# A change to a kernel

A Trainium2 kernel in raw Bass. Each change is traced through the code before it is run; then its result is given, and at the end why.

## The inputs

From the reference program:

~~~python
kernel_name = 'mk_audio_tower_d1_tok_audfeat256_r4_011a84'
~~~

The reference program's inputs, by name, type and shape:

~~~text
x: float32 [8, 375, 64]
L0_tok_l_in_w: float32 [192, 64]
L0_tok_l_in_b: float32 [192]
L0_tok_l_out_w: float32 [64, 64]
L0_tok_l_out_b: float32 [64]
L0_tok_ln1_g: float32 [64]
L0_tok_ln1_b: float32 [64]
L0_tok_ff_w1: float32 [256, 64]
L0_tok_ff_b1: float32 [256]
L0_tok_ff_w2: float32 [64, 256]
L0_tok_ff_b2: float32 [64]
L0_tok_ln2_g: float32 [64]
L0_tok_ln2_b: float32 [64]
L0_tok_m_in_w: float32 [192, 64]
L0_tok_m_in_b: float32 [192]
L0_tok_m_out_w: float32 [64, 64]
L0_tok_m_out_b: float32 [64]
L0_attn_W_Q: float32 [64, 64]
L0_attn_W_K: float32 [64, 64]
L0_attn_W_V: float32 [64, 64]
L0_ffn_Wq_pk: float32 [64, 512]
L0_ffn_pk_keys: float32 [2, 64, 8, 32]
L0_ffn_Wq: float32 [64, 512]
L0_ffn_keys_table: float32 [32768, 64]
L0_ffn_values_table: float32 [32768, 64]
L0_ffn_Wo: float32 [512, 64]
~~~

## The kernel

This version passes the check below. Parts that the changes do not touch are left out, as marked.

~~~python
from contextlib import ExitStack
import concourse.bass as bass
from concourse import mybir
import numpy as np
ALU = mybir.AluOpType
ACT = mybir.ActivationFunctionType
AX = mybir.AxisListType
F32 = mybir.dt.float32
F32R = mybir.dt.float32r
F16 = mybir.dt.float16
BF16 = mybir.dt.bfloat16
B, L, D = 8, 375, 64
NPAIR = B // 2
KSIZE = 32
LOUT = L - KSIZE + 1
NF = L // 2 + 1
S = NF + 1
XCH = 3
XROWS = L // XCH
H = 8
# ... lines 21 to 23 left out
TT = ((0, 128), (128, 128), (256, 88))
NT = len(TT)
# ... lines 26 to 29 left out
NCH = NKEY * NKEY // 128
# ... lines 31 to 47 left out
NWT = _at
BIAS = {n: i for i, n in enumerate(("bq1", "bk1", "bv1", "bo1", "g1", "b1", "fb1a", "fb1b", "fb2", "g2", "b2",
                                    "bq2", "bk2", "bv2", "bo2"))}
NBIAS = len(BIAS)
def audio_tower(nc, consts, xrows, xcols, weights, biases, pkw, wq, wo, tables, out):
    with ExitStack() as ctx:
        def sb(name, shape, dt=F32):
            return ctx.enter_context(nc.sbuf_tensor(name, shape, dt))
# ... lines 56 to 64 stand in the diff
        def weight(name):
# ... lines 66 to 73 stand in the diff
        def sb(name, shape, dt=F32):
            return ctx.enter_context(nc.sbuf_tensor(name, shape, dt))
        def sem(name):
            return ctx.enter_context(nc.semaphore(name))
        xr = sb("xr", [XROWS, XCH, B * D])
        xT = sb("xT", [128, NPAIR, L])
# ... lines 80 to 90 left out
        P = sb("P", [95, 4, 4, S])
        Z = sb("Z", [95, 4, 4])
# ... lines 93 to 112 left out
        s_const, s_dft, s_sel, s_x, s_xT, s_w = sem("s_const"), sem("s_dft"), sem("s_sel"), sem("s_x"), sem("s_xT"), sem("s_w")
        dft_done, sq_done, power_done, amp_done = sem("dft_done"), sem("sq_done"), sem("power_done"), sem("amp_done")
        last_done, src_done = sem("last_done"), sem("src_done")
        qk_mm, v_mm, q_ready, k_ready, v_ready = sem("qk_mm"), sem("v_mm"), sem("q_ready"), sem("k_ready"), sem("v_ready")
        qz_ready, score_done, max_done, ebias_done = sem("qz_ready"), sem("score_done"), sem("max_done"), sem("ebias_done")
# ... lines 118 to 132 left out
        with nc.Block() as block:
# ... lines 134 to 147 left out
            def _(pool):
# ... lines 149 to 154 left out
                def feed_values(par, p):
                    for kt, (k0, kn) in enumerate(QT):
                        blocks = vz[0:kn, par, kt, :].rearrange("p (h x) -> p h x", h=H)
                        for b2 in range(2):
                            c0 = 64 * b2
# ... lines 160 to 183 left out
            def _(pe):
# ... lines 185 to 219 left out
                def turn_probabilities(k, t):
                    hf, n = t % 2, QT[t // 4][1]
                    pe.wait_ge(pn_ready, k + 1)
                    pe.wait_ge(pt0_ready, k + 1)
                    pe.wait_ge(pt1_ready, k + 1)
                    for j in range(4):
                        for kt, (k0, kn) in enumerate(QT):
                            mm = nc.tensor.transpose(ps[0:kn, 4 + kt, 95 * j:95 * j + n],
                                                     P[0:n, t % 4, j, k0:k0 + kn], const("eye")[0:n, 0:n])
                    mm.then_inc(ptr_done, 1)
                def values(k, par, t):
# ... lines 231 to 234 left out
                    for j in range(4):
                        for kt, (k0, kn) in enumerate(QT):
                            at = 128 * (4 * hf + j) + 64 * b2
# ... lines 238 to 273 left out
                for b2 in range(2):
                    for hf in range(2):
                        for g in range(2):
                            if b2 == 0 and hf == 0:
                                pe.wait_ge(ln_done, g + 1)
                            bank = (4 * b2 + 2 * hf + g + 4) % 8
# ... lines 280 to 318 left out
            def _(act):
# ... lines 320 to 340 left out
                def exponentials(t):
                    hf, n = t % 2, QT[t // 4][1]
                    for j in range(4):
                        a = nc.scalar.activation(P[0:n, t % 4, j, :], ps[0:n, 2 * hf + j // 2, (j % 2) * S:(j % 2 + 1) * S],
                                                 ACT.Exp, bias=ebias[0:n, hf, j:j + 1], scale=DH ** -0.5,
                                                 accum_out=Z[0:n, t % 4, j:j + 1])
# ... lines 347 to 350 left out
                with act.Fori(0, NPAIR) as p:
                    def copy_turned(t):
                        act.wait_ge(ptr_done, 8 * p + t + 1)
                        nc.scalar.activation(PT[:, t % 2, 1, :], ps[0:95, 5, 0:380], ACT.Copy).then_inc(pt1_ready, 1)
# ... lines 355 to 370 left out
                for k in range(8):
                    b2, hf, g = k // 4, (k // 2) % 2, k % 2
                    act.wait_ge(ff1_mm, k + 1)
                    nc.scalar.activation(hff[:, b2, hf, 2 * S * g:2 * S * (g + 1)], ps[:, (k + 4) % 8, 0:2 * S], ACT.Relu,
                                         bias=bias(("fb1a", "fb1b")[hf])).then_inc(relu_done, 1)
# ... lines 376 to 384 left out
                nc.scalar.activation(s2[:, :], ps[:, 7, 0:S], ACT.Exp, bias=m2[:, 1:2], scale=DH ** -0.5,
                                     accum_out=z2[:, 0:1]).then_inc(soft2, 1)
# ... lines 387 to 391 left out
            def _(dve):
# ... lines 393 to 433 left out
                with dve.Fori(0, NPAIR // 2) as pp:
                    for par in range(2):
                        p = pp * 2 + par
                        def copy_turned(t):
                            dve.wait_ge(ptr_done, 8 * p + t + 1)
                            V.tensor_copy(PT[:, t % 2, 0, :], ps[0:95, 4, 0:380]).then_inc(pt0_ready, 1)
# ... lines 440 to 516 left out
def retention(nc, ps, hT, x2T, epst, const, weight):
    with ExitStack() as ctx:
        def sb(name, shape, dt=F32):
            return ctx.enter_context(nc.sbuf_tensor(name, shape, dt))
        def sem(name):
            return ctx.enter_context(nc.semaphore(name))
# ... lines 523 to 538 left out
        with nc.Block() as block:
# ... lines 540 to 625 left out
            def _(dve):
# ... lines 627 to 642 left out
                def decay(b):
                    for t, (t0, n) in enumerate(TT):
                        dve.wait_ge(score_mm, NT * b + t + 1)
                        if b >= 2:
                            dve.wait_ge(ret_mm, b - 1)
                        V.tensor_tensor(dec[0:n, b % 2, t, 0:LOUT - t0], ps[0:n, 3 * (b % 2) + t, 0:LOUT - t0],
                                        const("decay")[0:n, 0:LOUT - t0], ALU.mult).then_inc(dec_ready, 1)
                def add(b):
                    rows = slice(64 * (b % 2), 64 * (b % 2) + 64)
                    dve.wait_ge(ret_mm, b + 1)
                    V.tensor_tensor(hT[rows, b // 2, :], hT[rows, b // 2, :], ps[rows, 6 + b % 2, 0:LOUT], ALU.add).then_inc(ret_done, 1)
# ... lines 654 to 659 left out
def product_key_attention(nc, ps, hT, x2T, const, pkw, wq, wo, tables, out):
    with ExitStack() as ctx:
        def sb(name, shape, dt=F32):
            return ctx.enter_context(nc.sbuf_tensor("k_" + name, shape, dt))
        def sem(name):
            return ctx.enter_context(nc.semaphore("k_" + name))
        NDC = NCH // 2
        WINDOW = (0, 2, 3, 1)
        STEPS = 6 + 6 + 6 + 2 + 1 + 3 + 3 + 3
        SPLIT = (1, 3)
        SPLITS = [d for d in range(NDC) if d % 4 in SPLIT]
        NSPLIT = len(SPLITS)
        NPART = 2 * NSPLIT // 8
        FIRST_ROW = (2, 6)
        RING, SPLIT_RING = 8, 4
        LEAD = 5
        MID0, MID1 = 6, 7
# ... lines 677 to 679 left out
        wqh = sb("wqh", [64, 2, D])
        wos = sb("wos", [64, H, D])
        pkw_sb = sb("pkw_sb", [DKEY, H, 128])
        pkw0 = const("dft")[0:DKEY, 0:128 * H].rearrange("p (h x) -> p h x", h=H)
        wf = sb("wf", [64, H + 1, 2, NKEY])
        sel = sb("sel", [128, 2, 8, 128], F16)
        eye16 = sb("eye16", [128, 128], F16)
# ... lines 687 to 693 stand in the diff
        cand = sb("cand", [128, NT, NCAND])
        rc = sb("rc", [128, NT, NCAND])
        fin = sb("fin", [128, NT, TOPK])
        small = sb("small", [128, 5, NT])
        MX, AM, LOW, DT, EDT = range(5)
        off = sb("off", [128, NT])
        ecs = sb("ecs", [128, NT, NCAND])
        zs = sb("zs", [128, NT])
        gain = sb("gain", [128, 2, NT])
# ... lines 703 to 710 left out
        vw = sb("vw", [128, NT, D])
        qT = sb("qT", [128, 2, LOUT])
        P = sb("P", [128, NT, LOUT])
        nmax = sb("nmax", [128, NT])
        zz = sb("zz", [128, NT])
        rz = sb("rz", [128, NT])
        PT = sb("PT", [128, NT, LOUT])
        s_tab, tab_high_ready, tab_low_ready = [sem("s_tab0"), sem("s_tab1")], sem("tab_high_ready"), sem("tab_low_ready")
        high_done, low_done = sem("high_done"), sem("low_done")
# ... lines 720 to 725 stand in the diff
        a_ready, clamped, low_step, high_ready, x_mm, x_ready = (
            sem("a_ready"), sem("clamped"), sem("low_step"), sem("high_ready"), sem("x_mm"), sem("x_ready"))
        log_mm, e_done, w_done, main_done = sem("log_mm"), sem("e_done"), sem("w_done"), sem("main_done")
        gains_mm, gains_ready, kv_ready, vw_mm, vw_ready, q_mm, qT_ready = (
            sem("gains_mm"), sem("gains_ready"), sem("kv_ready"), sem("vw_mm"), sem("vw_ready"), sem("q_mm"), sem("qT_ready"))
        s_mm, nmax_done, p_done, rz_ready, pn_ready, pt_mm, pt_ready, pt1_ready = (
            sem("s_mm"), sem("nmax_done"), sem("p_done"), sem("prz_ready"), sem("pn_ready"), sem("ppt_mm"),
            sem("ppt_ready"), sem("pt1_ready"))
        y_mm, y_done = sem("y_mm"), sem("y_done")
        AHEAD = {q_mm: 1, gain_ready: 1, main_done: 8, y_done: 1}
        def ahead(s):
            return AHEAD[s]
        def wait_alone(eng, s, value):
            eng.wait_ge(s, value)
            eng.sem_inc(passed, 1)
# ... lines 741 to 745 left out
        def part_of(t, slot, pair, half):
            if isinstance(pair, int):
                at = (2 * pair + half) * NPART
# ... lines 749 to 755 left out
        def score_area(t, pj):
            return ((4 + pj, 0), (4 + pj, 128), (MID1, 0))[t]
        def rounds(eng, body):
            with eng.Fori(0, H // 2) as hh:
                for slot in range(2):
                    body.head(hh, slot)
                    with eng.Fori(0, NPAIR) as pair:
                        for par in range(2):
                            g = hh * 8 + pair + 4 * slot
                            i = hh * 16 + pair * 2 + (8 * slot + par)
                            body.item(i, slot, par, g, pair)
        with nc.Block() as block:
            @block.sync
            def _(sync):
                def load(slot, head):
                    if isinstance(head, int):
                        t, q = tables[head], wq[:, head, :]
                    else:
                        t = tables[bass.ds(head, 1)].rearrange("a p c d -> p (a c) d")
                        q = wq[:, bass.ds(head, 1), :].rearrange("p a d -> p (a d)")
                    sync.dma_start(tab[:, slot, :, :], t).then_inc(s_tab[slot], 16)
                    sync.dma_start(wqh[:, slot, :], q).then_inc(s_tab[slot], 16)
                for s, n in AHEAD.items():
                    sync.sem_inc(s, n)
                sync.dma_start(const("dft")[0:DKEY, 0:128 * H], pkw[:, 0:128 * H]).then_inc(s_load, 16)
# ... lines 781 to 803 stand in the diff
                        pe.wait_ge(low_step, n + 1)
                        pe.wait_ge(sim_ready, n + 2)
                    else:
                        pe.wait_ge(x_ready, 2 * n + 1)
                    bank = ps[:, MID0, :].bitcast(F16)
                    for k in range(2):
                        for t, (t0, m) in enumerate(TT):
                            mm = tr_(bank[:, LOUT * k + t0:LOUT * k + t0 + m],
# ... lines 812 to 818 left out
                def table_sum(i, slot, par, d):
                    sums = ps[:, 4 + par, 0:LOUT]
                    if d not in SPLITS:
                        at = 8 * WINDOW[d // 4] + 2 * (d % 4)
                        pe.wait_ge(w_done, i * NDC + (d + 1))
# ... lines 824 to 826 left out
                    else:
                        q = split_at(d)
                        at = 2 * (WINDOW[d // 4] * len(SPLIT) + SPLIT.index(d % 4))
# ... lines 830 to 835 left out
                        for k in range(2):
                            mm = mm_(sums, tab_high[:, slot, at + k, :], W_low[:, q % SPLIT_RING, k, :], start=False,
                                     stop=(d == NDC - 1 and k == 1))
                    mm.then_inc(main_done, 1)
                def spread_gains(i, pj):
                    pe.wait_ge(y_done, i + ahead(y_done))
                    pe.wait_ge(gain_ready, i + ahead(gain_ready))
                    for t, (t0, m) in enumerate(TT):
                        mm = tr_(ps[:, MID1, t0:t0 + m], gain[0:m, pj, t:t + 1].to_broadcast([m, 128]), eye[0:m, 0:m])
# ... lines 845 to 851 stand in the diff
                    for t, (t0, m) in enumerate(TT):
                        mm = mm_(ps[0:m, MID1, 64 * t:64 * t + 64], kv[0:64, t0:t0 + m], rhs, start=True, stop=True)
                    mm.then_inc(vw_mm, 1)
                def attention_scores(i, pj, last=False):
                    if not last:
                        pe.wait_ge(qT_ready, i + 1)
                    wait_alone(pe, vw_ready, i + 1)
                    for t, (t0, m) in enumerate(TT):
                        keys = t0 + m
                        bank, c0 = score_area(t, pj)
                        mm_(ps[0:m, bank, c0:c0 + keys], qT[64:128, pj, t0:t0 + m], kv[64:128, 0:keys], start=True, stop=False)
# ... lines 863 to 869 stand in the diff
                            if t >= kt:
                                mm = tr_(ps[0:kn, bank, c0 + t0 - k0:c0 + t0 - k0 + m], P[0:m, t, k0:k0 + kn], eye[0:m, 0:m])
                    mm.then_inc(pt_mm, 1)
                def attention_output(i):
                    pe.wait_ge(pt_ready, i + 1)
                    pe.wait_ge(pt1_ready, i + 1)
                    for t, (t0, m) in enumerate(TT):
                        for kt, (k0, kn) in enumerate(TT[:t + 1]):
# ... lines 878 to 898 left out
                pe.wait_ge(y_ready0, NT)
# ... lines 900 to 902 left out
                pe.wait_ge(x_ready, 2)
# ... lines 904 to 908 left out
                class Body:
                    @staticmethod
                    def head(hh, slot):
                        wait_alone(pe, s_tab[slot], hh * 32 + 32)
                        wait_alone(pe, tab_low_ready, hh * 16 + (8 * slot + 8))
                    @staticmethod
                    def item(i, slot, par, g, pair):
                        nj = 1 - par
# ... lines 917 to 944 stand in the diff
                spread_gains(n, 1)
                project_values(n, H - 1)
                attention_scores(n, 1, last=True)
                turn_probabilities(n, 1)
                attention_output(n)
            @block.scalar
            def _(act):
                A = nc.scalar.activation
                def copy_similarities(n):
                    act.wait_ge(sim_mm, n + 1)
# ... lines 955 to 957 left out
                    A(sS[0:88, 2, :, :], ps[0:88, MID0, 256:384], ACT.Copy).then_inc(sim_ready, 1)
                def candidate_weights(n):
                    act.wait_ge(rel_ready, n + 1)
                    A(ecs[:, :, :], ecs[:, :, :], ACT.Exp)
                    act.wait_ge(thr_step, n * 4 + 3)
                    A(small[:, EDT, :], small[:, DT, :], ACT.Exp).then_inc(ecs_ready, 1)
                def high_part(n):
                    act.wait_ge(clamped, n * 2 + 2)
                    A(spl[:, :, :, 0, :], aS[:, :, :, :], ACT.Copy).then_inc(high_ready, 1)
                def copy_turned(n, par, r):
                    act.wait_ge(x_mm, n * 2 + (r + 1))
                    A(X[:, par, 2 * r:2 * r + 2, :], ps[:, MID0, :].bitcast(F16)[:, 0:2 * LOUT], ACT.Copy).then_inc(x_ready, 1)
                def exponentials(i, d):
                    act.wait_ge(main_done, i * NDC + (d - RING + 1 + ahead(main_done)))
                    act.wait_ge(log_mm, i * NDC + (d + 1))
                    A(W[:, d % RING, :, :], ps[:, 2 * (d % 2):2 * (d % 2) + 2, 0:LOUT], ACT.Exp).then_inc(e_done, 1)
                def weights_high(i, d):
                    act.wait_ge(main_done, i * NDC + (split_before(d, SPLIT_RING) + 1 + ahead(main_done)))
                    act.wait_ge(w_done, i * NDC + (d + 1))
                    A(W_high[:, split_at(d) % SPLIT_RING, :, :], W[:, d % RING, :, :], ACT.Copy).then_inc(high_done, 1)
                def table_high(slot, loads, pair, half):
                    act.wait_ge(s_tab[slot], loads * 32)
                    o, rows = part_of(tab_high, slot, pair, half), rows_of(slot, pair, half)
                    A(o, rows, ACT.Copy).then_inc(tab_high_ready, 1)
                def copy_gains(i):
                    act.wait_ge(gains_mm, i + 1)
                    A(gains[:, :], ps[:, MID1, 0:LOUT], ACT.Copy).then_inc(gains_ready, 1)
                def copy_projected_values(i):
                    act.wait_ge(vw_mm, i + 1)
                    A(vw[:, 0:2, :], ps[:, MID1, 0:128], ACT.Copy)
                    A(vw[0:88, 2, :], ps[0:88, MID1, 128:192], ACT.Copy).then_inc(vw_ready, 1)
# ... lines 989 to 1001 stand in the diff
                    A(PT[0:88, 2, 0:88], ps[0:88, MID1, LOUT:LOUT + 88], ACT.Copy).then_inc(pt_ready, 1)
                act.wait_ge(wf_mm, 1)
                A(wf[:, 0, :, :], ps[0:64, 0:2, 0:64], ACT.Copy).then_inc(wf_ready, 1)
                act.wait_ge(zeroed, 6)
                copy_similarities(0)
                for p in range(2):
                    act.wait_ge(wf_mm, p + 2)
                    A(wf[:, 1:H, p, :], ps[0:64, 2 + p, 64:512].rearrange("p (h k) -> p h k", h=H - 1), ACT.Copy).then_inc(wf_ready, 1)
                for t, (t0, m) in enumerate(TT):
                    act.wait_ge(y_mm0, t + 1)
                    A(y[0:m, :, t, :], ps[0:m, (0, 1, 4)[t], :].rearrange("p (b d) -> p b d", b=B), ACT.Copy).then_inc(y_ready0, 1)
# ... lines 1013 to 1022 left out
                for d in range(LEAD - 2):
                    if d in SPLITS:
                        weights_high(0, d)
                class Body:
                    @staticmethod
                    def head(hh, slot):
                        pass
                    @staticmethod
# ... lines 1031 to 1071 stand in the diff
                    act.dma_start(out[:, t0:t0 + m, :].rearrange("b t d -> t b d"), y[0:m, :, t, :]).then_inc(s_out, 16)
                act.wait_ge(s_out, 16 * NT)
            @block.gpsimd
            def _(pool):
                G = nc.gpsimd
                def centre(n, a, o):
                    G.tensor_tensor(aS[:, :, a:4:2, :], sS[:, :, a, :].rearrange("p t (u j) -> p t u j", u=2),
                                    o.to_broadcast([128, NT, 2, 32]), ALU.subtract).then_inc(a_ready, 1)
# ... lines 1080 to 1083 left out
                def relative_sums(n):
                    pool.wait_ge(top_step, n * STEPS + 24)
                    G.tensor_tensor(ecs[:, :, :], cand[:, :, :], fin[:, :, 0:1].to_broadcast([128, NT, NCAND]), ALU.subtract).then_inc(rel_ready, 1)
# ... lines 1087 to 1089 left out
                def low_part(n):
                    pool.wait_ge(high_ready, n + 1)
                    G.tensor_tensor(spl[:, :, :, 1, :], aS[:, :, :, :],
                                    spl[:, :, :, 0, :], ALU.subtract).then_inc(low_step, 1)
# ... lines 1094 to 1098 left out
                def table_low(slot, head, pair, half):
                    pool.wait_ge(tab_high_ready, head * 8 + (pair * 2 + (half + 1)))
                    G.tensor_tensor(part_of(tab_low, slot, pair, half), rows_of(slot, pair, half),
                                    part_of(tab_high, slot, pair, half).bitcast(F32), ALU.subtract).then_inc(tab_low_ready, 1)
# ... lines 1103 to 1110 left out
                class Body:
                    @staticmethod
                    def head(hh, slot):
                        pass
                    @staticmethod
                    def item(i, slot, par, g, pair):
                        for d in range(NDC):
                            if d == 1:
# ... lines 1119 to 1143 stand in the diff
                    else:
                        wait_alone(dve, sim_ready, n + 1)
                    for t, (t0, m) in enumerate(TT):
                        for p in range(2):
                            o = top[0:m, t, p, 8:16] if second else top[0:m, t, p, 0:8]
                            V.max(o, (rp if second else sS)[0:m, t, p, :]).then_inc(top_step, 1)
                def halves_drop(n, p):
                    wait_alone(dve, top_step, n * STEPS + 6)
                    for t, (t0, m) in enumerate(TT):
                        V.match_replace(rp[0:m, t, p, :], top[0:m, t, p, 0:8], sS[0:m, t, p, :], NEG).then_inc(top_step, 1)
                def candidates(n):
                    dve.wait_ge(top_step, n * STEPS + 18)
                    for r, c, lo, hi, k in ((0, 0, 0, 4, 16), (1, 64, 4, 16, 3)):
                        V.tensor_tensor(cand[:, :, c:c + (hi - lo) * k].rearrange("p t (a b) -> p t a b", b=k),
                                        top[:, :, 1, lo:hi, None].to_broadcast([128, NT, hi - lo, k]),
                                        top[:, :, 0, None, 0:k].to_broadcast([128, NT, hi - lo, k]), ALU.add).then_inc(top_step, 1)
# ... lines 1160 to 1162 left out
                def sums_max(n, second):
                    wait_alone(dve, top_step, n * STEPS + (27 if second else 21))
                    for t in range(NT):
                        o = fin[:, t, 8:16] if second else fin[:, t, 0:8]
                        V.max(o, (rc if second else cand)[:, t, :]).then_inc(top_step, 1)
# ... lines 1168 to 1171 left out
                def threshold(n):
                    dve.wait_ge(top_step, n * STEPS + STEPS)
                    mx = fin[:, :, 0]
                    V.scalar_tensor_tensor(small[:, LOW, :], small[:, AM, :], -DELTA, fin[:, :, 15], ALU.mult, ALU.add).then_inc(thr_step, 1)
                    dve.wait_ge(thr_step, n * 4 + 1)
                    V.scalar_tensor_tensor(small[:, MX, :], mx, -80.0, small[:, LOW, :], ALU.add, ALU.max).then_inc(thr_step, 1)
                    dve.wait_ge(thr_step, n * 4 + 2)
                    V.tensor_tensor(small[:, DT, :], small[:, MX, :], mx, ALU.subtract).then_inc(thr_step, 1)
                    V.tensor_tensor(off[:, :], small[:, MX, :], top[:, :, 1, 0], ALU.subtract).then_inc(thr_step, 1)
# ... lines 1181 to 1185 left out
                def softmax_sum(n):
                    dve.wait_ge(ecs_ready, n + 1)
                    for t in range(NT):
                        V.scalar_tensor_tensor(ecs[:, t, :], cand[:, t, :], small[:, MX, t:t + 1], ecs[:, t, :], ALU.is_ge, ALU.mult,
                                               accum_out=zs[:, t:t + 1]).then_inc(z_done, 1)
                def token_gain(n, par):
                    dve.wait_ge(z_done, n * 3 + 3)
                    V.reciprocal(zs[:, :], zs[:, :]).then_inc(rz_z, 1)
                    dve.wait_ge(rz_z, n + 1)
                    V.tensor_tensor(gain[:, par, :], small[:, EDT, :], zs[:, :], ALU.mult).then_inc(gain_ready, 1)
                def weights(i, d):
                    dve.wait_ge(e_done, i * NDC + (d + 1))
                    V.scalar_tensor_tensor(W[:, d % RING, :, :], ps[:, 2 * (d % 2):2 * (d % 2) + 2, 0:LOUT], 0.0, W[:, d % RING, :, :],
                                           ALU.is_ge, ALU.mult).then_inc(w_done, 1)
                def scale_sums(i, pj):
                    dve.wait_ge(gains_ready, i + 1)
                    dve.wait_ge(main_done, i * NDC + ahead(main_done))
                    V.tensor_tensor(kv[:, :], ps[:, 4 + pj, 0:LOUT], gains[:, :], ALU.mult).then_inc(kv_ready, 1)
                def row_max(i, pj):
                    dve.wait_ge(s_mm, i + 1)
                    for t, (t0, m) in enumerate(TT):
# ... lines 1207 to 1213 stand in the diff
                    V.tensor_copy(PT[:, 1, 0:216], ps[:, 4 + pj, 0:216]).then_inc(pt1_ready, 1)
                def add_output(i, b):
                    dve.wait_ge(y_mm, i + 1)
                    for t, (t0, m) in enumerate(TT):
                        o = y[0:m, b, t, :] if isinstance(b, int) else y[0:m, bass.ds(b, 1), t, :].rearrange("p a d -> p (a d)")
                        a = V.scalar_tensor_tensor(o, ps[0:m, MID1, 64 * t:64 * t + 64], rz[0:m, t:t + 1], o, ALU.mult, ALU.add)
# ... lines 1220 to 1227 stand in the diff
                V.memset(sS[:, 2, :, :], 0.0).then_inc(zeroed, 1)
                V.memset(top[:, 2, :, :], 0.0).then_inc(zeroed, 1)
                V.memset(gain[:, :, :], 0.0).then_inc(zeroed, 1)
                V.memset(zz[:, :], 1.0).then_inc(zeroed, 1)
                cast(sel[:, :, :, :].rearrange("p w c m -> p (w c m)"), "sel")
                cast(eye16[:, :], "eye")
# ... lines 1234 to 1254 left out
                for pair in range(NPAIR):
                    for half in range(2):
                        V.tensor_tensor(part_of(tab_low, 0, pair, half), rows_of(0, pair, half),
                                        part_of(tab_high, 0, pair, half).bitcast(F32), ALU.subtract).then_inc(tab_low_ready, 1)
                halves(1)
                class Body:
                    @staticmethod
                    def head(hh, slot):
                        pass
                    @staticmethod
                    def item(i, slot, par, g, pair):
                        nj = 1 - par
                        for d in range(NDC):
                            if d + LEAD - 1 < NDC:
                                weights(i, d + LEAD - 1)
                            else:
                                weights(i + 1, d + LEAD - 1 - NDC)
                            if d == 0:
                                sums_max(i + 1, False)
# ... lines 1274 to 1309 stand in the diff
                row_max(n, 1)
                row_sum(n)
                copy_turned_probabilities(n, 1)
                add_output(n, B - 1)
def _constants():
    c = np.zeros((128, NCONST), np.float32)
# ... lines 1316 to 1403 left out
~~~

## The check

Each version is built for the chip and then run in the instruction-level simulator with its race detector on. The run must end, and the outputs must be finite and agree with the reference within bounds. A version can fail by a data race, a semaphore race, a deadlock, NaN or inf, wrong values, a read of memory that it has not written, or a refusal by the build. The simulator fills memory that was never written with NaN and refuses most reads of bytes that still belong to an earlier tile. The race detector takes semaphore waits and drains, with what follows from them, as order. Queue order serves between TensorE's matmuls and transposes, except in the row-tile case below; on another engine it does not order a compute instruction's write after an earlier compute instruction's read, whatever the distance. It also counts as data races, when nothing orders them, two engines on one PSUM bank and 32-partition quadrant, reads included; two matmuls from different row tiles of one tiling mode into one bank and quadrant; and two Pool instructions in which different Q7 cores both read or both write the same 16 partitions, the cores being counted from each operand's start partition. A wait on an engine's compute instruction covers its earlier compute instructions. Most reads of SBUF or PSUM bytes last written under another tensor's name are refused, padding included.

## Change 1, to the kernel above

~~~diff
--- before.py
+++ after.py
@@ -56,9 +56,6 @@
         ps = ctx.enter_context(nc.psum_tensor("ps", [128, 8, 512], F32))
         hT = sb("hT", [128, NPAIR, LOUT])
         cst = sb("cst", [128, NCONST])
-        wts = sb("wts", [128, NWT])
-        bia = sb("bia", [128, NBIAS])
-        epst = sb("epst", [128, 1])
         x2T = sb("x2T", [128, NPAIR, LOUT])
         def const(name):
             return cst[:, CONST[name][0]:CONST[name][1]]
@@ -66,8 +63,12 @@
             return wts[:, WT[name][0]:WT[name][1]]
         def bias(name):
             return bia[:, BIAS[name]:BIAS[name] + 1]
-        token_mixer(nc, ps, hT, const, weight, bias, epst, cst, wts, bia, consts, xrows, xcols, weights, biases)
-        retention(nc, ps, hT, x2T, epst, const, weight)
+        with ExitStack() as early:
+            wts = early.enter_context(nc.sbuf_tensor("wts", [128, NWT], F32))
+            bia = early.enter_context(nc.sbuf_tensor("bia", [128, NBIAS], F32))
+            epst = early.enter_context(nc.sbuf_tensor("epst", [128, 1], F32))
+            token_mixer(nc, ps, hT, const, weight, bias, epst, cst, wts, bia, consts, xrows, xcols, weights, biases)
+            retention(nc, ps, hT, x2T, epst, const, weight)
         product_key_attention(nc, ps, hT, x2T, const, pkw, wq, wo, tables, out)
 def token_mixer(nc, ps, hT, const, weight, bias, epst, cst, wts, bia, consts, xrows, xcols, weights, biases):
     with ExitStack() as ctx:
@@ -687,7 +688,8 @@
         eyeb = sb("eyeb", [128, 128], BF16)
         causb = sb("causb", [128, 128], BF16)
         y = sb("y", [128, B, NT, D])
-        xs = sb("xs", [64, 2, LOUT])
+        xs = sb("xs", [64, LOUT])
+        xq = sb("xq", [64, 2, LOUT])
         sS = sb("sS", [128, NT, 2, NKEY])
         rp = sb("rp", [128, NT, 2, NKEY])
         top = sb("top", [128, NT, 2, TOPK])
@@ -720,6 +722,7 @@
         s_load, s_wo, s_out, passed = sem("s_load"), sem("s_wo"), sem("s_out"), sem("passed")
         cast_done, zeroed, wf_mm, wf_ready, y_mm0, y_ready0 = (
             sem("cast_done"), sem("zeroed"), sem("wf_mm"), sem("wf_ready"), sem("y_mm0"), sem("y_ready0"))
+        tok_ready, xq_ready = sem("tok_ready"), sem("xq_ready")
         xs_ready, sim_mm, sim_ready, top_step, thr_step, rel_ready, ecs_ready, z_done, rz_z, gain_ready = (
             sem("xs_ready"), sem("sim_mm"), sem("sim_ready"), sem("top_step"), sem("thr_step"), sem("rel_ready"), sem("ecs_ready"),
             sem("z_done"), sem("rz_z"), sem("gain_ready"))
@@ -781,23 +784,40 @@
                 sync.dma_start(pkw_sb[:, :, :].rearrange("p a b -> p (a b)"), pkw[:, 128 * H:256 * H]).then_inc(s_load, 16)
                 load(0, 0)
                 sync.dma_start(wos[:, :, :], wo).then_inc(s_wo, 16)
-                load(1, 1)
-                with sync.Fori(0, H // 2 - 1) as hh:
-                    for slot in range(2):
-                        wait_alone(sync, main_done, hh * (16 * NDC) + (8 * NDC * (slot + 1) + ahead(main_done)))
-                        wait_alone(sync, q_mm, hh * 16 + (8 * (slot + 1) + ahead(q_mm)))
-                        load(slot, hh * 2 + (slot + 2))
-                sync.wait_ge(s_tab[0], 32 * (H // 2))
-                sync.sem_inc(s_tab[0], 32)
+                for half in range(2):
+                    sync.dma_start(xq[:, half, :], x2T[64 * half:64 * half + 64, 0, :]).then_inc(xq_ready, 16)
+                for n in range(1, 3):
+                    wait_alone(sync, sim_mm, n)
+                    sync.dma_start(xs[:, :], x2T[64 * (n % 2):64 * (n % 2) + 64, n // 2, :]).then_inc(xs_ready, 16)
+                class Body:
+                    @staticmethod
+                    def head(hh, slot):
+                        wait_alone(sync, main_done, hh * (16 * NDC) + (8 * NDC * slot + ahead(main_done)))
+                        wait_alone(sync, q_mm, hh * 16 + (8 * slot + ahead(q_mm)))
+                        load(1 - slot, (hh * 2 + (slot + 1)) % H)
+                    @staticmethod
+                    def item(i, slot, par, g, pair):
+                        def tokens(half, at):
+                            return x2T[64 * half:64 * half + 64, bass.ds(at % NPAIR, 1), :].rearrange("p a s -> p (a s)")
+                        wait_alone(sync, q_mm, i + (1 + ahead(q_mm)))
+                        sync.dma_start(xq[:, par, :], tokens(par, pair + 1)).then_inc(xq_ready, 16)
+                        wait_alone(sync, sim_mm, i + 3)
+                        sync.dma_start(xs[:, :], tokens(1 - par, pair + (1 + par))).then_inc(xs_ready, 16)
+                rounds(sync, Body)
             @block.tensor
             def _(pe):
                 mm_, tr_ = nc.tensor.matmul, nc.tensor.transpose
                 eye = const("eye")
                 def similarities(n, par, head):
-                    wait_alone(pe, xs_ready, n + 1)
+                    if isinstance(n, int) and n == 0:
+                        pe.wait_ge(tok_ready, 1)
+                    else:
+                        if not isinstance(n, int):
+                            pe.wait_ge(x_ready, n * 2 - 2)
+                        wait_alone(pe, xs_ready, n * 16)
                     for t, (t0, m) in enumerate(TT):
                         rhs = (wf[:, head, :, :] if isinstance(head, int) else wf[:, bass.ds(head, 1), :, :].rearrange("p a b k -> p (a b) k"))
-                        mm = mm_(ps[0:m, MID0, 128 * t:128 * t + 128], xs[:, par, t0:t0 + m], rhs, start=True, stop=True)
+                        mm = mm_(ps[0:m, MID0, 128 * t:128 * t + 128], xs[:, t0:t0 + m], rhs, start=True, stop=True)
                     mm.then_inc(sim_mm, 1)
                 def turn_scores(n, r):
                     if r == 0:
@@ -845,7 +865,8 @@
                     mm.then_inc(gains_mm, 1)
                 def queries(i, slot, par, pj):
                     wait_alone(pe, kv_ready, i + 1)
-                    mm_(ps[64:128, 4 + pj, 0:LOUT], wqh[:, slot, :], xs[:, par, :], start=True, stop=True).then_inc(q_mm, 1)
+                    wait_alone(pe, xq_ready, i * 16 + 32)
+                    mm_(ps[64:128, 4 + pj, 0:LOUT], wqh[:, slot, :], xq[:, par, :], start=True, stop=True).then_inc(q_mm, 1)
                 def project_values(i, head):
                     wait_alone(pe, kv_ready, i + 1)
                     rhs = wos[:, head, :] if isinstance(head, int) else wos[:, bass.ds(head, 1), :].rearrange("p a d -> p (a d)")
@@ -863,7 +884,7 @@
                         mm = mm_(ps[0:m, bank, c0 + t0:c0 + keys], eyeb[0:m, 0:m], causb[0:m, 0:m], start=False, stop=True)
                     mm.then_inc(s_mm, 1)
                 def turn_probabilities(i, pj):
-                    pe.wait_ge(p_done, i + 1)
+                    pe.wait_ge(p_done, i * 3 + 3)
                     for kt, (k0, kn) in enumerate(TT):
                         bank, c0 = ((MID1, 0), (4 + pj, 0), (MID1, LOUT))[kt]
                         for t, (t0, m) in enumerate(TT):
@@ -917,28 +938,30 @@
                         for d in range(NDC):
                             pe.wait_ge(w_done, i * NDC + (d + LEAD - 1))
                             if d + LEAD < NDC:
+                                if d + LEAD == NDC // 2:
+                                    pe.wait_ge(x_ready, i * 2 + 2)
                                 log_weights(i, par, d + LEAD)
                             else:
                                 if d + LEAD == NDC:
-                                    pe.wait_ge(x_ready, i * 2 + 4)
+                                    pe.wait_ge(x_ready, i * 2 + 3)
                                 log_weights(i + 1, nj, d + LEAD - NDC)
                             table_sum(i, slot, par, d)
-                            if d == 0:
+                            if d == 1:
                                 spread_gains(i, nj)
-                            if d == 3:
+                            if d == 5:
                                 queries(i, slot, par, nj)
                                 project_values(i, g // 4 if par else ((g + 31) // 4) % 8)
-                            if d == 5:
-                                attention_scores(i, nj)
                             if d == 6:
                                 similarities(i + 2, par, (g + 1) // 4)
-                            if d == 8:
+                            if d == 7:
+                                attention_scores(i, nj)
+                            if d == 9:
                                 turn_scores(i + 1, 0)
-                            if d == 9:
+                            if d == 12:
+                                turn_probabilities(i, nj)
+                            if d == 13:
                                 turn_scores(i + 1, 1)
-                            if d == 10:
-                                turn_probabilities(i, nj)
-                            if d == 12:
+                            if d == 14:
                                 attention_output(i)
                 rounds(pe, Body)
                 n = H * B
@@ -989,13 +1012,11 @@
                 def copy_queries(i, par, pj):
                     act.wait_ge(q_mm, i + (1 + ahead(q_mm)))
                     A(qT[64:128, par, :], ps[64:128, 4 + pj, 0:LOUT], ACT.Copy, scale=D ** -0.5).then_inc(qT_ready, 1)
-                def probabilities(i, pj):
+                def probabilities(i, pj, t):
                     act.wait_ge(nmax_done, i * 3 + 3)
-                    for t, (t0, m) in enumerate(TT):
-                        bank, c0 = score_area(t, pj)
-                        a = A(P[0:m, t, 0:t0 + m], ps[0:m, bank, c0:c0 + t0 + m], ACT.Exp, bias=nmax[0:m, t:t + 1],
-                              accum_out=zz[0:m, t:t + 1])
-                    a.then_inc(p_done, 1)
+                    m, (bank, c0) = TT[t][1], score_area(t, pj)
+                    A(P[0:m, t, 0:TT[t][0] + m], ps[0:m, bank, c0:c0 + TT[t][0] + m], ACT.Exp, bias=nmax[0:m, t:t + 1],
+                      accum_out=zz[0:m, t:t + 1]).then_inc(p_done, 1)
                 def copy_turned_probabilities(i):
                     act.wait_ge(pt_mm, i + 1)
                     A(PT[:, 0, :], ps[:, MID1, 0:LOUT], ACT.Copy)
@@ -1031,41 +1052,45 @@
                     def item(i, slot, par, g, pair):
                         nj = 1 - par
                         for d in range(NDC):
+                            if d == 6:
+                                high_part(i + 1)
+                            if d == 10:
+                                copy_turned(i + 1, nj, 0)
                             if d + LEAD < NDC:
                                 exponentials(i, d + LEAD)
                             else:
                                 exponentials(i + 1, d + LEAD - NDC)
-                            if d == 6:
-                                high_part(i + 1)
                             if (d + LEAD - 2) % NDC in SPLITS:
                                 if d + LEAD - 2 < NDC:
                                     weights_high(i, d + LEAD - 2)
                                 else:
                                     weights_high(i + 1, d + LEAD - 2 - NDC)
-                            if d == 1:
+                            if d == 2:
                                 copy_gains(i)
                             if d == 4:
+                                candidate_weights(i + 1)
+                            if d == 6:
                                 copy_queries(i, par, nj)
                                 copy_projected_values(i)
-                            if d == 5:
-                                candidate_weights(i + 1)
                             if d == 7:
                                 copy_similarities(i + 2)
-                            if d == 8:
-                                probabilities(i, nj)
-                            if d == 9:
-                                copy_turned(i + 1, nj, 0)
                             if d == 10:
+                                probabilities(i, nj, 0)
+                            if d == 11:
+                                probabilities(i, nj, 1)
+                                probabilities(i, nj, 2)
+                            if d == 13:
+                                copy_turned_probabilities(i)
+                            if d == 14:
                                 copy_turned(i + 1, nj, 1)
-                            if d == 11:
-                                copy_turned_probabilities(i)
-                            if d == 13:
+                            if d == 15:
                                 table_high(1 - slot, i // 16 + (1 + slot), pair, par)
                 rounds(act, Body)
                 n = H * B
                 copy_gains(n)
                 copy_projected_values(n)
-                probabilities(n, 1)
+                for t in range(NT):
+                    probabilities(n, 1, t)
                 copy_turned_probabilities(n)
                 act.wait_ge(y_done, n + 1 + ahead(y_done))
                 for t, (t0, m) in enumerate(TT):
@@ -1119,25 +1144,21 @@
                                 centre_second(i + 1)
                             if d == 2:
                                 relative_sums(i + 1)
-                            if d == 5:
+                            if d == 4:
                                 centre_first(i + 1)
-                            if d == 7:
-                                low_part(i + 1)
                             if (d + LEAD - 2) % NDC in SPLITS:
                                 if d + LEAD - 2 < NDC:
                                     weights_low(i, d + LEAD - 2)
                                 else:
                                     weights_low(i + 1, d + LEAD - 2 - NDC)
-                            if d == 14:
+                            if d == 6:
+                                low_part(i + 1)
+                            if d == 15:
                                 table_low(1 - slot, i // 8 + 1, pair, par)
                 rounds(pool, Body)
             @block.vector
             def _(dve):
                 V = nc.vector
-                def take_tokens(par, pair):
-                    s = x2T[64 * par:64 * par + 64, pair, :] if isinstance(pair, int) else \
-                        x2T[64 * par:64 * par + 64, bass.ds(pair, 1), :].rearrange("p a s -> p (a s)")
-                    V.tensor_copy(xs[:, par, :], s).then_inc(xs_ready, 1)
                 def halves_max(n, second):
                     if second:
                         wait_alone(dve, top_step, n * STEPS + 12)
@@ -1207,7 +1228,7 @@
                         bank, c0 = score_area(t, pj)
                         V.tensor_reduce(nmax[0:m, t:t + 1], ps[0:m, bank, c0:c0 + t0 + m], AX.X, ALU.max, negate=True).then_inc(nmax_done, 1)
                 def row_sum(i):
-                    dve.wait_ge(p_done, i + 1)
+                    dve.wait_ge(p_done, i * 3 + 3)
                     V.reciprocal(rz[:, :], zz[:, :]).then_inc(rz_ready, 1)
                 def copy_turned_probabilities(i, pj):
                     dve.wait_ge(pt_mm, i + 1)
@@ -1220,8 +1241,7 @@
                     a.then_inc(y_done, 1)
                 def cast(o, name):
                     V.tensor_copy(o, const(name)).then_inc(cast_done, 1)
-                take_tokens(0, 0)
-                take_tokens(1, 0)
+                V.tensor_copy(xs[:, :], x2T[0:64, 0, :]).then_inc(tok_ready, 1)
                 V.memset(wf[:, H, :, :], 0.0).then_inc(wf_ready, 1)
                 V.memset(ps[:, 5, :], 0.0).then_inc(zeroed, 1)
                 V.memset(qT[:, 1, :], 0.0).then_inc(zeroed, 1)
@@ -1274,36 +1294,35 @@
                             if d == 1:
                                 sums_drop(i + 1)
                             if d == 2:
+                                sums_max(i + 1, True)
+                            if d == 3:
+                                threshold(i + 1)
+                            if d == 4:
                                 scale_sums(i, nj)
-                            if d == 3:
-                                sums_max(i + 1, True)
-                            if d == 4:
-                                threshold(i + 1)
-                                dve.wait_ge(q_mm, i + 1 + ahead(q_mm))
-                                take_tokens(par, (pair + 1) % 4)
                             if d == 5:
                                 clamp_scores(i + 1)
+                            if d == 6:
+                                softmax_sum(i + 1)
                             if d == 7:
+                                token_gain(i + 1, nj)
+                            if d == 8:
+                                halves_max(i + 2, False)
+                            if d == 9:
                                 row_max(i, nj)
-                            if d == 8:
-                                softmax_sum(i + 1)
-                            if d == 9:
+                            if d == 10:
+                                halves_drop(i + 2, 0)
+                            if d == 11:
+                                halves_drop(i + 2, 1)
+                            if d == 12:
+                                halves_max(i + 2, True)
+                            if d == 13:
                                 row_sum(i)
-                                token_gain(i + 1, nj)
-                            if d == 10:
-                                halves_max(i + 2, False)
-                            if d == 11:
-                                halves_drop(i + 2, 0)
                                 copy_turned_probabilities(i, nj)
-                            if d == 12:
-                                halves_drop(i + 2, 1)
-                            if d == 13:
-                                add_output(i, pair * 2 if par else ((pair + 3) % 4) * 2 + 1)
                             if d == 14:
-                                halves_max(i + 2, True)
-                            if d == 15:
                                 candidates(i + 2)
                                 largest_score(i + 2)
+                            if d == 15:
+                                add_output(i, pair * 2 if par else ((pair + 3) % 4) * 2 + 1)
                 rounds(dve, Body)
                 n = H * B
                 scale_sums(n, 1)
~~~

### Trace

1. Diff in order.
- The tower scopes `wts`, `bia`, `epst` to an inner stack, with `x2T` now allocated before them.
- `xs` shrinks to `[64, LOUT]`, and `xq [64, 2, LOUT]` plus semaphores `tok_ready`, `xq_ready` are new.
- Sync gains token DMAs and a `rounds` body that holds the table loads.
- PE `similarities` waits on `tok_ready`, `x_ready`, and `xs_ready` in units of 16. `queries` reads `xq`. `p_done` counts three per item. The PE, ACT, Pool and DVE schedules move (MID0, MID1, banks 4 and 5, X, gain).
- ACT `probabilities` is split per t.
- DVE `take_tokens` is removed, with its `q_mm` wait.

2. Scope and space. `weight` and `bias` are closures over `wts` and `bia`, assigned before `token_mixer` runs. `product_key_attention(nc, ps, hT, x2T, const, pkw, wq, wo, tables, out)` takes none of the three released tensors. Growth is 344·4 = LOUT·4 = 1376 bytes less the freed weights, so no sum is needed (LOUT = 344).

3. Who writes `xs`? DVE copies token 0 and incs `tok_ready`; `similarities(0)` waits for it. Sync then waits `sim_mm` 1 and loads half 1, pair 0 (token 1, `xs_ready` 16), then `sim_mm` 2 and half 0, pair 1 (token 2, 32). Item i waits `sim_mm` i+3 and loads `tokens(1 - par, pair + (1 + par))`. At i=0 that is half 1, pair 1, token 3, reaching 48. At i=1 it is half 0, pair 2, token 4, reaching 64. At i=7, pair = (3+2)%4 = 1, half 0: token 10 mod 8 = 2, reaching 160. `similarities(i+2)` wants 16(i+2): 32 at item 0, 160 at item 8, 1040 at item 63. All are supplied one item earlier. Only one `xs` DMA is in flight at a time, since the next needs a PE result that waited for the last.

4. `xq`. Two starting DMAs give 32, and `queries(0)` waits for 32, so both have fully landed. Item i waits `q_mm` i+2; with 1 ahead, that is `queries(i)` finished. It then refills `xq[:, par]` with pair+1, to be used at i+2. `queries(1)` waits 48, `queries(63)` waits 1040 = 32 + 63·16. Each later refill is issued only after PE saw the preceding total, so a later DMA cannot fill an earlier count. Head wrap at i=6: (3+1)%4 = 0, correct.

5. Can sync block? Item 7 ends on `sim_mm` 10, at PE item 7 d=6. Head (0,1) then waits `main_done` 128+8 and `q_mm` 9: items 0..7 complete. It loads slot 0 with head 2, as the removed loop did. PE item 8 first needs `xq_ready` 160 and `xs_ready` 160, both issued by item 7. ACT item 8 d=15 waits `s_tab[0]` 64, which this load gives. At head (3,1) the load index is 8 % 8 = 0, and `s_tab[0]` becomes 160 = (3+2)·32, replacing the removed `sem_inc`. Slot 1: head (hh,0) brings 32(hh+1), matching `i // 16 + 1`. No cycle.

6. Are the table overwrites ordered? `load(1 - slot, ...)` waits for every sum that used that slot. The PE had waited `tab_low_ready` at that phase's head, so the low and high conversions that read `tab` had ended.

7. MID0. `similarities(i+2)` waits `x_ready` 2i+2, so both copies for item i are out. ACT d=7 copies it and DVE d=8 reads `sS`. `turn_scores(i+1, 0)` at d=9 waits `sim_ready` i+3, then ACT d=10 copies. `turn_scores(i+1, 1)` at d=13 waits `x_ready` 2i+3. ACT copies at d=14. The next similarities call waits 2i+4. Closed.

8. Is X read too early? At d=11 the PE waits only 2i+3, so only `X[:, nj, 0:2]` is ready. It produces d'=0..4 in this item and 5..7 next, then at d=3 waits 2(i+1)+2 before d'=8. `log_weights` is left out. Table order `WINDOW = (0, 2, 3, 1)` indexed by `d // 4` follows overlapping pairs of aS entries, so X quarter d//4 is consistent; d'<8 needs quarters 0 and 1. The printed lines raise no mismatch. The missing body remains a small uncertainty.

9. `spl` reuse: ACT `high_part(i+1)` at d=6 overwrites what PE `turn_scores(i, 1)` read at previous d=13. ACT waited its `x_mm` at previous d=14. Good.

10. MID1 chain.
- PE d=1 waits `y_done` i+1, the previous `add_output` at DVE d=15, and ACT d=2 copies.
- DVE d=4 scales and gives `kv_ready`; PE d=5 writes queries in bank 4+nj and values in MID1.
- ACT d=6 copies both. PE d=7 waits `qT_ready` and `vw_ready`, and DVE d=9 takes maxima.
- ACT d=10 and 11 make three `p_done`. PE d=12 waits 3i+3 and transposes.
- ACT and DVE d=13 copy. PE d=14 waits both, DVE d=15 adds.
Next item's first sum into bank 4+nj follows `pt1_ready`. No two engines share a bank unordered.

11. Cross waits around the ring: ACT d=10 `copy_turned` stands before `exponentials(i, 15)`. It needs PE d=9, which needs weights 12 (DVE d=8), `low_step` (Pool d=6) and ACT d=7. Pool d=6 needs ACT's `high_part` at d=6 start, which needs DVE d=5, then Pool d=4, then threshold at DVE d=3. Each dependency is strictly earlier, so no deadlock. ACT `candidate_weights` at d=4 likewise needs DVE d=3 and Pool d=2.

12. DVE data. `top_step` order is still 24 (d=0), sums_drop, 30 (d=2), threshold (d=3); then the i+2 steps 6, 12, 18 at d=8, 10/11, 12, with candidates at 14. `gain[:, nj]` is rewritten at d=7, after PE read it: DVE d=4 waited `gains_ready`, which followed `gains_mm`. `cand` is rewritten at d=14 after `z_done` was waited at d=7. `rz` from d=13 reaches `add_output` through `pt1_ready` and `y_mm`. `zz` rewrites come after a later DVE `nmax_done`.

13. The removed `q_mm` wait on DVE guarded only `xs`. After the loop, `probabilities(n, 1, t)` gives three increments against n*3+3. The last `xs` and `xq` DMAs (both totals 1056, highest wait 1040) are awaited by nobody. Nothing printed touches those bytes or counts afterwards; the Trainium skill does not say how a block end treats them.

14. Operand legality: SBUF to SBUF fp32 DMAs issued from SP, partitions from dim 0, 64 rows, no cast. The DVE copy is on partitions 0..63. Both are legal.

15. Weighing: no printed line gives a fault. The riskiest new access is the `xs` refill under `similarities`, closed by `wait_alone(sync, sim_mm, i + 3)` and `wait_alone(pe, xs_ready, n * 16)`. Remaining risks are the unawaited tail DMAs and the hidden prologue. The forecast is that the version should pass.

Verdict before the run: it passes the check (chance of passing: 75 in 100).

### Result

The version failed with a semaphore race.

~~~text
SemaphoreRace: The program ends on core 0 but no engine of the core is ordered after these semaphore increments. Wait for each on core 0 before the program ends (a plain Pool drain also waits for Pool's own DMAs):
  semaphore $200 k_xq_ready: SP (I-1999) (incremented it to 1056)
  semaphore $201 k_xs_ready: SP (I-2014) (incremented it to 1056)
~~~

## Trying a fix

Step 13 names the fault: both totals, `xq_ready` (`$200`) and `xs_ready` (`$201`), end at 1056 while the highest wait is 1040. The two SP increments in the message are the last item's refills. SP must await both after `rounds(sync, Body)`, where the removed loop awaited `s_tab[0]`.

~~~diff
--- before.py
+++ after.py
@@ -805,4 +805,6 @@
                         sync.dma_start(xs[:, :], tokens(1 - par, pair + (1 + par))).then_inc(xs_ready, 16)
                 rounds(sync, Body)
+                sync.wait_ge(xq_ready, 16 * (H * B + 2))
+                sync.wait_ge(xs_ready, 16 * (H * B + 2))
             @block.tensor
             def _(pe):
~~~

Each semaphore receives two starting DMAs and 64 refills, so 16 * 66 = 1056 is reached exactly and SP ends after every increment. The refills are already issued, so the waits cannot block. ACT already waits for `s_tab` up to 160 and 128, and the message lists no other semaphore. The remaining risk is a fault that a later part of the check would report. Chance of passing: 93 in 100.

The patched version passed the check.

The run confirms that both waits are reached and leave no unordered increment; the patched version was not run on a chip. The patch cures the fault. It gives up only an end of SP's program that does not await its last two DMAs, and the change stays whole. In the cause, "SP must await both" is too strict: the message asks that some engine "of the core" be ordered after them.

## Why change 1 failed

The deciding rule comes from the message: some engine must be ordered after each DMA's increment before the program ends. Before the change, the last `xs_ready` increment was met by the wait `n + 1` at n = 65. By the Trainium skill's DMA page, the full count means that the data has landed.

Whether a chip is harmed is unclear: no later printed instruction reads those bytes.

The trace in hindsight. Step 13 had the right numbers and drew no fault from them. It rested on "Nothing printed touches those bytes or counts afterwards", assuming that an increment without a later user needs no order.

The test against data use was the wrong one. The question was whether any engine is ordered after the last increment. `rounds(sync, Body)` is the last line of the sync block in the failing version, and its item ends in a `dma_start`. The kernel already showed the pattern for its output DMAs, with `act.wait_ge(s_out, 16 * NT)`. The patched version gives `sync` the same kind of closing wait.

Step 15 repeated the tail as a remaining risk but ranked it below a pass. Its sentence "no printed line gives a fault" was false: the two `dma_start` lines in `item`, set against the printed waits, give it. The counts of steps 3, 4 and 5 hold on recounting.

To carry over. When a change adds a DMA or alters how often one runs, compare its semaphore's final total with the highest value any engine waits for. A surplus prefetch that is kept at the tail needs a wait, on some engine of the core, or for one of Pool's own DMAs a plain Pool drain, before the program ends, even if its data is never used.
